# A change to a kernel

A Trainium2 kernel in raw Bass. Each change is traced through the code before it is run; then its result is given, and at the end why.

## The inputs

From the reference program:

~~~python
kernel_name = 'mk_gnn_preln_d1_gnn_r64_31dd4a'
_drawn_inputs = setup_inputs
def setup_inputs(seed: int=0):
    np.random.seed(seed)
    _w = jnp.asarray
    def _rec_inputs():
        import jax
        import jax.numpy as jnp
        _gk = jax.random.key(seed)
        x = -0.0005121 + 1.001 * jax.random.normal(jax.random.fold_in(_gk, 1), (100000, 32), jnp.float32)
        src = jax.random.randint(jax.random.fold_in(_gk, 2), (50000,), 0, 100000, jnp.int32)
        dst = jnp.minimum((100000 * jax.random.uniform(jax.random.fold_in(_gk, 3), (50000,)) ** 2.0).astype(jnp.int32), 99999)
        _o = jnp.argsort(dst, stable=True)
        src = src[_o]
        dst = dst[_o]
        edge_attr_2 = jax.random.uniform(jax.random.fold_in(_gk, 11), (50000, 2), jnp.float32, 0.0, 1)
        return (x, src, dst, edge_attr_2)
    x, src, dst, edge_attr_2 = _rec_inputs()
    def _L0_gnn_setup():
        import jax, jax.numpy as jnp
        import numpy as np
        N_NODES = 100000
        N_EDGES = 50000
        IN_CH = 32
        OUT_CH = 32
        DIM = 2
        KSIZE = 3
        def _basis(pseudo):
            p = jnp.clip(pseudo, 0.0, 1.0)
            grid = jnp.linspace(0.0, 1.0, KSIZE, dtype=p.dtype)
            dist = jnp.abs(p[:, :, None] - grid[None, None, :])
            b = jnp.maximum(1.0 - dist * (KSIZE - 1), 0.0)
            basis = jnp.einsum('ea,eb->eab', b[:, 0], b[:, 1])
            return basis.reshape(p.shape[0], -1)
        key = jax.random.key(seed)
        k1, k2, k3, k4, k5, k6 = jax.random.split(key, 6)
        x = jax.random.normal(k1, (N_NODES, IN_CH), dtype=jnp.float32)
        pseudo = jax.random.uniform(k2, (N_EDGES, DIM), dtype=jnp.float32)
        weight = jax.random.normal(k3, (KSIZE * KSIZE, IN_CH, OUT_CH), dtype=jnp.float32) / np.sqrt(IN_CH)
        root_w = jax.random.normal(k4, (OUT_CH, IN_CH), dtype=jnp.float32) / np.sqrt(IN_CH)
        root_b = jax.random.normal(k5, (OUT_CH,), dtype=jnp.float32) * 0.01
        edge_index = jax.random.randint(k6, (2, N_EDGES), 0, N_NODES, dtype=jnp.int64)
        return {'x': x, 'pseudo': pseudo, 'weight': weight, 'root_w': root_w, 'root_b': root_b, 'edge_index': edge_index}
    _L0_gnn_all = _L0_gnn_setup()
    _L0_gnn_in = {k: v for k, v in _L0_gnn_all.items() if k in ('weight', 'root_w', 'root_b')}
    del _L0_gnn_all
    return {'x': x, 'src': src, 'dst': dst, 'edge_attr_2': edge_attr_2, 'L0_gnn_weight': _L0_gnn_in['weight'], 'L0_gnn_root_w': _L0_gnn_in['root_w'], 'L0_gnn_root_b': _L0_gnn_in['root_b']}
def setup_inputs(seed=0):
    import zlib
    import numpy as np
    out = dict(_drawn_inputs(seed))
    spreads = {}
    factors = {'L0_gnn_root_b': 7.219}
    for name, (base, spread) in spreads.items():
        noise = np.random.default_rng([zlib.crc32(name.encode()), seed]).standard_normal(out[name].shape)
        drawn = base * np.exp(spread * noise) if base else spread * noise
        out[name] = jnp.asarray(drawn.astype(out[name].dtype))
    for name, factor in factors.items():
        out[name] = (out[name] * factor).astype(out[name].dtype)
    return out
~~~

## The kernel

This version passes the check below. Parts that the changes do not touch are left out, as marked.

~~~python
import math
from contextlib import ExitStack
import concourse.bass as bass
from concourse import mybir
F32 = mybir.dt.float32
I32 = mybir.dt.int32
ALU = mybir.AluOpType
ACT = mybir.ActivationFunctionType
AX_X = mybir.AxisListType.X
ds = bass.ds
P = 128
GT = 4
EARLY = 6
SLOTS = 6
MAP_SLOTS = 3
MAPS = 8
SECTIONS = ((0, 18, 2), (18, 40, 3), (40, 59, 4), (59, 76, 5), (76, 98, 6))
PAD_NODE = 1 << 20
EPS = 1e-5
RECIP_SHIFT = 14
CB = 16
RING = 18
DIRECT = 15
BIAS_LAG = 10
FRONT_PACE = 9 / 5
def chunk_steps(groups, chunks, blocks, edges, edges_in_group):
    fronts, closes = [], []
    for c in range(chunks):
        front = math.floor(FRONT_PACE * c)
        if c >= RING:
            front = max(front, closes[c - RING] + 4)
        if c:
            front = max(front, fronts[-1] + 1)
        fronts.append(front)
        past = [s for s in range(4, groups + 3) if low_bound(s - 3, blocks, edges, edges_in_group) >= CB * (c + 1) + 0.01]
        close = past[0] if past else groups + 3
        closes.append(max([close, front + 3] + [n + 1 for n in closes[-1:]]))
    return fronts, closes
def low_bound(g, blocks, edges, edges_in_group):
    return blocks * (max(g - 1, 0) * edges_in_group / edges) ** 2
def build_gnn(nc, x, src, dst, edge_attr, weight, root_w, root_b, out):
    N, C = x.shape
    E = src.shape[0]
    K = weight.shape[0]
    KS = 3
    D = edge_attr.shape[1]
    assert C == 32 and K == KS * KS and D == 2
    CW = C + 1
    NB = -(-N // P)
    EG = GT * P
    GRP = -(-E // EG)
    TILES = GRP * GT
# ... lines 53 to 55 left out
    MAX_WIN = max(win for _, _, win in SECTIONS)
    for _, _, win in SECTIONS:
        assert all(n // win == n * -(-(1 << RECIP_SHIFT) // win) >> RECIP_SHIFT for n in range(NB))
    CC = CB * C
    NCH = -(-NB // CB)
    LAST = NCH - 1
    AGG_B = max(NB + MAX_WIN - 1, NCH * CB)
    AGG_COLS = AGG_B * CW
    QUADS = CB // 4
# ... lines 65 to 67 left out
    fronts, closes = chunk_steps(GRP, NCH, N / P, E, EG)
    STEPS = closes[-1] + 1
    assert STEPS >= GRP + 3
    with ExitStack() as ctx:
        def sb(name, shape, dt=F32):
            return ctx.enter_context(nc.sbuf_tensor(name, shape, dt))
        def sem(name):
            return ctx.enter_context(nc.semaphore(name))
        bank = [ctx.enter_context(nc.psum_tensor(f"bank{i}", [P, 512], F32)) for i in range(8)]
        maps_dram = nc.dram_tensor("basis_maps", (GRP, GT, MAPS, P), F32).ap()
# ... lines 78 to 80 left out
        col_f = sb("col_f", [P, 1])
        eps = sb("eps", [P, 1])
        zero = sb("zero", [P, 1])
        src_idx = sb("src_idx", [P, TILES], I32)
        minus_plane = sb("minus_plane", [P, TILES])
        rel = sb("rel", [P, TILES])
        base_row = sb("base_row", [1, TILES], I32)
        sweeps_i = sb("sweeps_i", [1, 1], I32)
        w_bd = sb("w_bd", [P, K, P])
        root_t = sb("root_t", [P, P])
        center = sb("center", [P, P])
        quarter = sb("quarter", [P, C])
        bias = sb("bias", [P, C])
        xg_early = sb("xg_early", [P, EARLY, GT * C])
        MAP_PIECES = ((0, 32), (32, 96), (96, GRP))
        consts_made = sem("consts_made")
        pool_consts = sem("pool_consts")
        rows_padded = sem("rows_padded")
        dst_in = sem("dst_in")
        idx_in = sem("idx_in")
        idx_rows_in = sem("idx_rows_in")
        idx_made = sem("idx_made")
        psum_zero = sem("psum_zero")
        attr_in = sem("attr_in")
        attr_clipped = sem("attr_clipped")
        hats_made = sem("hats_made")
        maps_made = sem("maps_made")
        maps_out = [sem(f"maps_out{n}") for n in range(len(MAP_PIECES))]
        weights_in = sem("weights_in")
        weights_done = sem("weights_done")
        weights_placed = sem("weights_placed")
        root_in = sem("root_in")
        bias_in = sem("bias_in")
        step_done = sem("step_done")
        zeros_made = sem("zeros_made")
        agg_zero = sem("agg_zero")
        agg_zero_in = sem("agg_zero_in")
        tables_up = sem("tables_up")
        sweeps_made = sem("sweeps_made")
        range_up = sem("range_up")
        root_up = sem("root_up")
        early_in = [sem(f"early_in{g}") for g in range(EARLY)]
        CONSTS = 6 + 8 + 2 + 1
        TABLE_STEPS = 7
        def gather(rows, idx, landed):
            return nc.gpsimd.indirect_dma_start(
                out=rows, out_offset=None, in_=x,
                in_offset=bass.IndirectOffsetOnAxis(idx, 0)).then_inc(landed, 16)
        with ExitStack() as st:
            def tmp(name, shape, dt=F32):
                return st.enter_context(nc.sbuf_tensor(name, shape, dt))
# ... lines 132 to 137 left out
            blk_m = tmp("blk_m", [GRP, GT, P])
            pl_f = tmp("pl_f", [GRP, GT, P])
            maps_r = tmp("maps_r", [GRP, GT, MAPS, P])
            ZERO_ROW, ZERO_ROWS = 1024, 10
            zeros = tmp("zeros", [P, ZERO_ROW])
            w_c = tmp("w_c", [P, K, C])
            iota_i = tmp("iota_i", [P, P], I32)
            col_i = tmp("col_i", [P, 1], I32)
            root_bd = tmp("root_bd", [P, P])
            attr_r = tmp("attr_r", [GRP, EG * D])
            attr_c = tmp("attr_c", [GRP, EG * D])
            rel_f = tmp("rel_f", [GRP, GT, P])
            low = tmp("low", [GRP, GT])
            low_c = tmp("low_c", [GRP, GT])
            high = tmp("high", [GRP, GT])
            span = tmp("span", [GRP, GT])
            root_of_bound = tmp("root_of_bound", [P, 1])
            bound = tmp("bound", [P, 1])
            below = tmp("below", [P, 1])
# ... lines 157 to 167 left out
            DMA_END = ZERO_ROW * ZERO_ROWS
            ACT_CUTS = (DMA_END, DMA_END + 3000, DMA_END + 6800, DMA_END + 14200)
            DVE_CUTS = (DMA_END + 14200, AGG_COLS)
            def turned(table):
                return table[:].rearrange("g q (e t) -> g q t e", t=GT)
            def by_place(table):
                return table[:].rearrange("g q (t e) -> g q t e", t=GT)
            def group_major(row):
                return row.rearrange("p (q g) -> p g q", q=GT)
            MANY = full_groups // 16 * 16
            def load_tables(sp):
                def load_rows(rows, ints, landed):
                    sp.dma_start(rows[0:MANY, :], ints[0:MANY * EG].rearrange("(g e) -> g e", e=EG)).then_inc(landed, 16)
                    sp.dma_start(rows[MANY:full_groups, :],
                                 ints[MANY * EG:full_groups * EG].rearrange("(g e) -> g e", e=EG)).then_inc(landed, 16)
                    sp.dma_start(rows[full_groups:GRP, 0:tail_edges],
                                 ints[full_groups * EG:E].rearrange("(g e) -> g e", g=1)).then_inc(landed, 16)
                sp.wait_ge(rows_padded, 1)
                load_rows(dst_r[:].rearrange("g q p -> g (q p)"), dst, dst_in)
                sp.wait_ge(rows_padded, 3)
                load_rows(src_r[:], src, idx_rows_in)
                for q in range(4):
                    sp.dma_start(w_c[q * C:(q + 1) * C, :, :], weight.rearrange("k i o -> i k o")).then_inc(weights_in, 16)
                sp.wait_ge(consts_made, 3)
                for b in range(4):
                    sp.dma_start(root_bd[b * C:(b + 1) * C, b * C:(b + 1) * C], root_w).then_inc(root_in, 16)
                sp.dma_start(bias[:], root_b.rearrange("(a c) -> a c", a=1).broadcast_to([P, C])).then_inc(bias_in, 16)
                sp.wait_ge(maps_made, 2)
                for n, (g0, g1) in enumerate(MAP_PIECES):
                    sp.dma_start(maps_dram[g0:g1, :, :, :].rearrange("g q m p -> g (q m p)"),
                                 maps_r[g0:g1, :, :, :].rearrange("g q m p -> g (q m p)")).then_inc(maps_out[n], 16)
                sp.wait_ge(sweeps_made, 1)
                sp.wait_ge(idx_made, 1)
                sp.wait_ge(weights_placed, 4)
            def make_hats(act):
                act.dma_start(src_idx[:, 0:EARLY * GT].rearrange("p (g t) -> p g t", t=GT),
                              src[0:EARLY * EG].rearrange("(g p t) -> p g t", p=P, t=GT)).then_inc(idx_in, 16)
                act.wait_ge(rows_padded, 2)
                act.dma_start(attr_r[0:MANY, :],
                              edge_attr[0:MANY * EG, :].rearrange("(g e) d -> g (e d)", e=EG)).then_inc(attr_in, 16)
                act.dma_start(attr_r[MANY:full_groups, :],
                              edge_attr[MANY * EG:full_groups * EG, :].rearrange("(g e) d -> g (e d)", e=EG)
                              ).then_inc(attr_in, 16)
                act.dma_start(attr_r[full_groups:GRP, 0:tail_edges * D],
                              edge_attr[full_groups * EG:E, :].rearrange("(g e) d -> g (e d)", g=1)).then_inc(attr_in, 16)
                act.wait_ge(zeros_made, 1)
                act.dma_start(agg[:, 0:DMA_END].rearrange("p (n z) -> p n z", n=ZERO_ROWS),
                              zeros[:].unsqueeze(1).broadcast_to([P, ZERO_ROWS, ZERO_ROW])).then_inc(agg_zero_in, 16)
                act.wait_ge(consts_made, 1)
                def clear(n):
                    cols = slice(ACT_CUTS[n], ACT_CUTS[n + 1])
                    nc.scalar.copy(agg[:, cols], zero[:].broadcast_to([P, cols.stop - cols.start])).then_inc(agg_zero, 1)
                clear(0)
                act.wait_ge(attr_clipped, 1)
                one_attr = attr_c[:].rearrange("g (q e t d) -> g q t e d", q=GT, t=GT, d=D)
                for d in range(D):
                    for n, sign in enumerate((-1.0, 1.0)):
                        for q in range(GT):
                            last = nc.scalar.activation(
                                maps_r[:, q, 2 * d + n, :].rearrange("g (t e) -> g t e", t=GT), one_attr[:, q, :, :, d],
                                ACT.Relu, bias=-sign, scale=2 * sign)
                        last.then_inc(hats_made, 1)
                clear(1)
                act.wait_ge(weights_done, 2)
                act.wait_ge(consts_made, 6)
                for q in range(4):
                    rows = slice(q * C, (q + 1) * C)
                    nc.scalar.copy(w_bd[rows, :, rows], w_c[rows, :, :]).then_inc(weights_placed, 1)
                clear(2)
                act.wait_ge(sweeps_made, 1)
            def gather_early(pool):
                nc.gpsimd.iota(iota_i[:], pattern=[[1, P]], base=0, channel_multiplier=0).then_inc(pool_consts, 1)
                nc.gpsimd.iota(col_i[:], pattern=[[1, 1]], base=0, channel_multiplier=1).then_inc(pool_consts, 1)
                pool.wait_ge(idx_in, 16)
                for g in range(EARLY):
                    for t in range(GT):
                        gather(xg_early[:, g, t * C:(t + 1) * C], src_idx[:, g * GT + t:g * GT + t + 1], early_in[g])
                pool.wait_ge(sweeps_made, 1)
                pool.wait_ge(idx_made, 1)
            def make_tables(dve):
                done = [0]
                def step(ins):
                    done[0] += 1
                    ins.then_inc(step_done, 1)
                    dve.wait_ge(step_done, done[0])
# ... lines 253 to 267 left out
                nc.vector.tensor_copy(iota_row[:], iota_i[:]).then_inc(consts_made, 1)
                nc.vector.tensor_copy(col_f[:], col_i[:]).then_inc(consts_made, 1)
                nc.vector.memset(bank[7][:], 0.0).then_inc(psum_zero, 1)
                dve.wait_ge(consts_made, CONSTS - 1)
                nc.vector.tensor_scalar(ident[:], iota_row[:], col_f[:, 0:1], None, ALU.is_equal).then_inc(consts_made, 1)
                step(nc.vector.tensor_scalar(root_of_bound[:], col_f[:], -1.0, (N / P) ** 0.5 * EG / E, ALU.add, ALU.mult))
                step(nc.vector.tensor_tensor(bound[:], root_of_bound[:], root_of_bound[:], ALU.mult))
                nc.vector.tensor_scalar(below[:], bound[:], -1.0, None, ALU.add)
                def clear():
                    for at in range(DVE_CUTS[0], DVE_CUTS[1], 512):
                        end = min(at + 512, DVE_CUTS[1])
                        last = nc.vector.tensor_copy(agg[:, at:end], bank[7][:, 0:end - at])
                    last.then_inc(agg_zero, 1)
                dve.wait_ge(attr_in, 3 * 16)
                nc.vector.tensor_scalar(attr_c[:], attr_r[:], 0.0, 1.0, ALU.max, ALU.min).then_inc(attr_clipped, 1)
                dve.wait_ge(consts_made, CONSTS)
                step(nc.vector.tensor_tensor(center[:], center[:], ident[:], ALU.add))
# ... lines 285 to 303 left out
                for i in range(2):
                    nc.vector.tensor_tensor(maps_r[:, :, 4 + 2 * i:6 + 2 * i, :],
                                            maps_r[:, :, i:i + 1, :].broadcast_to([GRP, GT, 2, P]),
                                            maps_r[:, :, 2:4, :], ALU.mult).then_inc(maps_made, 1)
                dve.wait_ge(weights_in, 4 * 16)
                grid = w_c[:].rearrange("p (a b) o -> p a b o", a=KS)
# ... lines 310 to 312 left out
                for a in (0, 2):
                    nc.vector.tensor_tensor(grid[:, a, :, :], grid[:, a, :, :], grid[:, 1, :, :],
                                            ALU.subtract).then_inc(weights_done, 1)
                dve.wait_ge(root_up, 1)
                nc.vector.tensor_copy(root_t[:], bank[3][:, 0:P])
# ... lines 318 to 332 left out
                step(nc.vector.tensor_tensor(sweeps_f[:], widest[:], again[:], ALU.add))
                nc.vector.tensor_scalar(sweeps_i[:], sweeps_f[:], 1.0, None, ALU.add).then_inc(sweeps_made, 1)
                nc.vector.tensor_copy(base_row[:].rearrange("p (g q) -> p g q", q=GT),
                                      group_major(bank[5][0:1, 0:TILES]))
                dve.wait_ge(tables_up, 2)
                nc.vector.tensor_scalar(minus_plane[:].rearrange("p (g q) -> p g q", q=GT),
                                        group_major(bank[1][:, 0:TILES]), -1.0, None, ALU.mult)
                step(nc.vector.tensor_copy(rel[:].rearrange("p (g q) -> p g q", q=GT), group_major(bank[2][:, 0:TILES])))
                dve.wait_ge(tables_up, 3)
                nc.vector.tensor_copy(src_idx[:, EARLY * GT:].rearrange("p (g t) -> p g t", t=GT),
                                      bank[6][:, 0:TILES].rearrange("p (t g) -> p g t", t=GT)[:, EARLY:GRP, :]
                                      ).then_inc(idx_made, 1)
                dve.wait_ge(psum_zero, 1)
                clear()
                dve.wait_ge(sweeps_made, 1)
                dve.wait_ge(idx_made, 1)
            def turn_tables(pe):
                pe.wait_ge(consts_made, CONSTS)
                pe.wait_ge(root_in, 4 * 16)
                nc.tensor.transpose(bank[3][:, 0:P], root_bd[:], ident[:]).then_inc(root_up, 1)
                pe.wait_ge(step_done, TABLE_STEPS + 1)
                nc.tensor.transpose(bank[0][0:1, 0:GRP], early_tile[:], ident[0:GRP, 0:GRP])
                for i, row in ((5, low_c), (4, span)):
                    for q in range(GT):
                        last = nc.tensor.transpose(bank[i][0:1, q * GRP:(q + 1) * GRP], row[:, q:q + 1], ident[0:GRP, 0:GRP])
                last.then_inc(range_up, 1)
                for i, table in ((1, pl_f), (2, rel_f)):
                    for q in range(GT):
                        last = nc.tensor.transpose(bank[i][:, q * GRP:(q + 1) * GRP], table[:, q, :],
                                                   ident[0:GRP, 0:GRP])
                    last.then_inc(tables_up, 1)
                by_slot = src_f[:].rearrange("g (p t) -> g t p", t=GT)
                for t in range(GT):
                    last = nc.tensor.transpose(bank[6][:, t * GRP:(t + 1) * GRP], by_slot[:, t, :], ident[0:GRP, 0:GRP])
                last.then_inc(tables_up, 1)
                pe.wait_ge(idx_made, 1)
                pe.wait_ge(weights_placed, 4)
                pe.wait_ge(sweeps_made, 1)
            load_tables(nc.sync)
            make_hats(nc.scalar)
            gather_early(nc.gpsimd)
            make_tables(nc.vector)
            turn_tables(nc.tensor)
        with ExitStack() as st:
            def tmp(name, shape, dt=F32):
                return st.enter_context(nc.sbuf_tensor(name, shape, dt))
            node = [tmp(f"node{s}", [P, CC]) for s in range(RING)]
            nxt = tmp("nxt", [P, CC])
# ... lines 381 to 391 left out
            std = [tmp(f"std{s}", [P, GT]) for s in range(2)]
            rstd = [tmp(f"rstd{s}", [P, GT]) for s in range(2)]
            scaled = [tmp(f"scaled{s}", [P, GT, MAX_WIN]) for s in range(2)]
            onehot = [tmp(f"onehot{s}", [P, GT, P]) for s in range(2)]
            placed = [tmp(f"placed{s}", [P, GT, MAX_WIN, CW]) for s in range(2)]
            nrelu = tmp("nrelu", [P, CC])
            nstd = [tmp(f"nstd{s}", [P, P]) for s in range(2)]
            nrstd = [tmp(f"nrstd{s}", [P, CB]) for s in range(2)]
            deg = tmp("deg", [P, CB])
            ps_xc, ps_n, ps_msg, ps_root = bank[0][:, 0:P], bank[1], bank[3], bank[6]
            ps_var, ps_nvar, ps_nstd = bank[2][:, 0:GT], bank[2][:, P:2 * P], bank[0][:, P:2 * P]
            ps_win = [bank[4 + t // 2][:, t % 2 * 256:t % 2 * 256 + MAX_WIN * CW] for t in range(GT)]
            pv_rdeg, pv_mean = bank[7][:, 0:CB], bank[7][:, CB:CB + DIRECT * C]
            ORDER = (1, 7, 3, 5, 0, 2, 6, 8)
            MIDDLE = 4
            S = {n: sem(n) for n in (
                "mask_done", "turned", "xc_made", "sq_done", "relu_done", "var_made", "std_done", "rstd_done",
                "scaled_done", "spread_done", "msg_made", "count_done", "away_done", "onehot_done", "placed_done",
                "win_made", "win_added", "moved_on")}
            T = {n: sem("n_" + n) for n in (
# ... lines 412 to 418 left out
            def win_of(g):
                return next(win for g0, g1, win in SECTIONS if g0 <= g < g1)
            def mask_of(g):
                g0, win = next((g0, win) for g0, g1, win in SECTIONS if g0 <= g < g1)
                at = mask_at[g0] + (g - g0) * GT * win
                return mask[:, at:at + GT * win].rearrange("p (t w) -> p t w", t=GT)
            def masks_until(g):
                return sum(g0 <= g for g0, g1, win in SECTIONS)
            front = {s: c for c, s in enumerate(fronts)}
            back = {s + 1: c for c, s in enumerate(fronts)}
            summing = {s + 3: c for c, s in enumerate(fronts)}
            close = {s: c for c, s in enumerate(closes)}
            def backs_before(s):
                return sum(b < s for b in back)
            def biased_after(g):
                return [c for c, s in enumerate(fronts) if min(max(s + BIAS_LAG, EARLY), closes[c] - 1, GRP - 1) == g]
            def summed_before(s):
                return sum(at < s for at in summing)
            def dmas(c):
                return 2 if c == LAST else 1
            def dmas_of_slot(c):
                return sum(dmas(i) for i in range(c % RING, c + 1, RING))
            def blocks_view(a, c):
                blocks = last_blocks if c == LAST else CB
                return a[c * CC // C * P:(c * CB + blocks) * P, :].rearrange("(b p) c -> p b c", p=P)
            def node_view(c):
                blocks = last_blocks if c == LAST else CB
                return node[c % RING][:, 0:blocks * C].rearrange("p (b c) -> p b c", b=blocks)
            def node_tail():
                return node[LAST % RING][0:tail_nodes, last_blocks * C:(last_blocks + 1) * C]
            sweeps = nc.values_load(sweeps_i[0:1, 0:1], min_val=1, max_val=NB + 1)
            with nc.Fori(0, sweeps):
                with nc.Block() as block:
                    @block.gpsimd
                    def _(pool):
                        def add_bias(c):
                            pool.wait_ge(T["summed"], c + 1)
                            pool.wait_ge(bias_in, 16)
                            nodes = node[c % RING][:].rearrange("p (b c) -> p b c", b=CB)
                            nc.gpsimd.tensor_tensor(nodes, nodes, bias[:].unsqueeze(1).broadcast_to([P, CB, C]), ALU.add
                                                    ).then_inc(T["biased"], 1)
                        for g in range(EARLY, GRP):
                            slot = g % SLOTS
                            if g - SLOTS >= EARLY:
                                pool.wait_ge(S["turned"], g - SLOTS + 1)
                            for t in range(GT):
                                gather(xg[slot][:, t * C:(t + 1) * C], src_idx[:, g * GT + t:g * GT + t + 1], landed[slot])
                            for c in biased_after(g):
                                add_bias(c)
                    @block.sync
                    def _(sp):
                        def load_maps(g):
                            slot = g % MAP_SLOTS
                            for n, (g0, g1) in enumerate(MAP_PIECES):
                                if g == g0:
                                    sp.wait_ge(maps_out[n], 16)
                            if g >= MAP_SLOTS:
                                sp.wait_ge(S["spread_done"], g - MAP_SLOTS + 1)
                            for q in range(GT):
                                sp.dma_start(maps[slot][q * C:(q + 1) * C, :, :].rearrange("c m p -> c (m p)"),
                                             maps_dram[g, q:q + 1, :, :].rearrange("q m p -> q (m p)")
                                             .broadcast_to([C, MAPS * P])).then_inc(map_in[slot], 16)
                        def load_nodes(c):
                            slot = c % RING
                            if c >= RING:
                                sp.wait_ge(stored[slot], 16 * dmas_of_slot(c - RING))
                            elif c * CC >= 8 * EG:
                                for n in range(len(MAP_PIECES)):
                                    sp.wait_ge(maps_out[n], 16)
                                sp.wait_ge(agg_zero_in, 16)
                            sp.dma_start(node_view(c), blocks_view(x, c)).then_inc(x_in[slot], 16)
                            if c == LAST:
                                sp.dma_start(node_tail(), x[full_blocks * P:N, :]).then_inc(x_in[slot], 16)
                        def store_nodes(c):
                            slot = c % RING
                            sp.wait_ge(T["closed"], c + 1)
                            sp.wait_ge(T["last_closed"], c + 1)
                            sp.dma_start(blocks_view(out, c), node_view(c)).then_inc(stored[slot], 16)
                            if c == LAST:
                                sp.dma_start(out[full_blocks * P:N, :], node_tail()).then_inc(stored[slot], 16)
                        load_maps(0)
                        for s in range(-2, STEPS + 1):
                            if 0 <= s + 1 < GRP and s >= 0:
                                load_maps(s + 1)
                            if s - 1 in close:
                                store_nodes(close[s - 1])
                            if s + 2 in front:
                                load_nodes(front[s + 2])
                        for slot in range(RING):
                            sp.wait_ge(stored[slot], 16 * sum(dmas(c) for c in range(slot, NCH, RING)))
                    @block.vector
                    def _(dve):
                        def make_masks(n):
                            g0, g1, win = SECTIONS[n]
                            tiles = (g1 - g0) * GT
                            nc.vector.tensor_tensor(
                                mask[:, mask_at[g0]:mask_at[g0] + tiles * win].rearrange("p (t w) -> p t w", t=tiles),
                                rel[:, g0 * GT:g1 * GT].unsqueeze(2).broadcast_to([P, tiles, win]),
                                iota_row[:, 0:win].unsqueeze(1).broadcast_to([P, tiles, win]),
                                ALU.is_equal).then_inc(S["mask_done"], 1)
                        def turn(g):
                            if g < EARLY:
# ... lines 521 to 529 left out
                        def invert(g):
                            dve.wait_ge(S["std_done"], g + 1)
                            nc.vector.reciprocal(rstd[g % 2][:], std[g % 2][:]).then_inc(S["rstd_done"], 1)
                        def scale_mask(g):
                            wb = win_of(g)
                            dve.wait_ge(S["rstd_done"], g + 1)
                            dve.wait_ge(S["mask_done"], masks_until(g))
                            nc.vector.tensor_tensor(scaled[g % 2][:, :, 0:wb], mask_of(g),
                                                    rstd[g % 2][:].unsqueeze(2).broadcast_to([P, GT, wb]),
                                                    ALU.mult).then_inc(S["scaled_done"], 1)
                        def spread_rows(g):
                            dve.wait_ge(map_in[g % MAP_SLOTS], (g // MAP_SLOTS + 1) * 16 * GT)
# ... lines 542 to 548 left out
                        def place(g):
# ... lines 550 to 555 left out
                            nc.vector.tensor_tensor(
                                placed[g % 2][:, :, 0:wb, 0:C],
                                scaled[g % 2][:, :, 0:wb].unsqueeze(3).broadcast_to(shape),
                                ps_msg[:, 0:GT * C].rearrange("p (q c) -> p q c", q=GT).unsqueeze(2).broadcast_to(shape),
                                ALU.mult).then_inc(S["placed_done"], 1)
                        def window_starts(g):
                            _, values = nc.values_load_multi_w_load_instructions(
                                base_row[0:1, g * GT:(g + 1) * GT], engines=[dve.engine], min_val=0, max_val=NB - 1,
                                skip_runtime_bounds_check_because="made below NB")
                            return values
# ... lines 566 to 576 left out
                        blocks = lambda a, n: a.rearrange("p (b c) -> p b c", b=n)
                        def invert_nodes(c):
                            dve.wait_ge(T["std_up"], c + 1)
                            nc.vector.reciprocal(
                                nrstd[c % 2][:].rearrange("p (q b) -> p q b", q=QUADS),
                                ps_nstd.rearrange("p (q b) -> p q b", q=QUADS)[:, :, 0:4]).then_inc(T["rstd"], 1)
                        def scale_root(c):
                            dve.wait_ge(T["root"], c + 1)
                            dve.wait_ge(T["rstd"], c + 1)
                            product = blocks(ps_root[:], CB)
                            nc.vector.tensor_tensor(product, product, nrstd[c % 2][:].unsqueeze(2).broadcast_to([P, CB, C]),
                                                    ALU.mult).then_inc(T["part"], 1)
                        def add_root(c):
                            dve.wait_ge(T["part"], c + 1)
                            nc.vector.tensor_tensor(node[c % RING][:], node[c % RING][:], ps_root[:], ALU.add
                                                    ).then_inc(T["summed"], 1)
                        def sums_of(c):
                            return blocks(agg[:, c * CB * CW:(c + 1) * CB * CW], CB)
                        def degree(c, s):
                            dve.wait_ge(S["win_added"], min(s - 3, GRP) * GT)
                            if c:
                                dve.wait_ge(T["rdeg"], c)
                            nc.vector.tensor_scalar(deg[:], sums_of(c)[:, :, C], 1.0, None, ALU.max).then_inc(T["deg"], 1)
                        def invert_degree(c):
                            dve.wait_ge(T["deg"], c + 1)
                            if c:
                                dve.wait_ge(T["last_closed"], c)
                            nc.vector.reciprocal(pv_rdeg, deg[:]).then_inc(T["rdeg"], 1)
                        def mean_message(c):
                            dve.wait_ge(T["rdeg"], c + 1)
                            if c:
                                dve.wait_ge(T["closed"], c)
                            nc.vector.tensor_tensor(
                                blocks(pv_mean, DIRECT), sums_of(c)[:, 0:DIRECT, 0:C],
                                pv_rdeg[:, 0:DIRECT].unsqueeze(2).broadcast_to([P, DIRECT, C]), ALU.mult
                            ).then_inc(T["mean"], 1)
                            last = slice(DIRECT * C, CC)
                            dve.wait_ge(T["biased"], c + 1)
                            nc.vector.scalar_tensor_tensor(
                                out=node[c % RING][:, last], in0=sums_of(c)[:, DIRECT, 0:C], scalar=pv_rdeg[:, DIRECT:CB],
                                in1=node[c % RING][:, last], op0=ALU.mult, op1=ALU.add).then_inc(T["last_closed"], 1)
                        def add_mean(c):
                            nodes = node[c % RING]
                            dve.wait_ge(T["mean"], c + 1)
                            nc.vector.tensor_tensor(nodes[:, 0:DIRECT * C], nodes[:, 0:DIRECT * C], pv_mean, ALU.add
                                                    ).then_inc(T["closed"], 1)
                        for s in range(STEPS):
# ... lines 624 to 665 left out
                        for g0, g1, win in SECTIONS:
# ... lines 667 to 669 left out
                            nc.vector.tensor_scalar(base_row[:, cols], base_row[:, cols], float(win), float(NB - 1),
                                                    ALU.add, ALU.min).then_inc(S["moved_on"], 1)
                        dve.wait_ge(S["moved_on"], 2 * len(SECTIONS))
                    @block.scalar
                    def _(act):
                        def square(g):
                            act.wait_ge(S["xc_made"], g + 1)
                            if g >= 2:
                                act.wait_ge(S["var_made"], g - 1)
                            nc.scalar.activation(sq[g % 2][:], ps_xc, ACT.Square).then_inc(S["sq_done"], 1)
                        def rectify(g):
                            if g >= 2:
                                act.wait_ge(S["msg_made"], g - 1)
                            nc.scalar.activation(spread[g % 2][:, 0, :], ps_xc, ACT.Relu
                                                 ).then_inc(S["relu_done"], 1)
                        def deviation(g):
                            act.wait_ge(S["var_made"], g + 1)
                            if g >= 2:
                                act.wait_ge(S["rstd_done"], g - 1)
                            nc.scalar.activation(std[g % 2][:], ps_var, ACT.Sqrt, bias=eps[:, 0:1]
                                                 ).then_inc(S["std_done"], 1)
                        def count(g):
                            wb = win_of(g)
                            act.wait_ge(S["mask_done"], masks_until(g))
                            if g >= 2:
                                act.wait_ge(S["win_made"], (g - 1) * GT)
                            nc.scalar.copy(placed[g % 2][:, :, 0:wb, C:CW], mask_of(g).unsqueeze(3)
                                           ).then_inc(S["count_done"], 1)
                        def distances(g):
                            if g >= 2:
                                act.wait_ge(S["win_made"], (g - 1) * GT)
                            for t in range(GT):
                                at = g * GT + t
                                nc.scalar.activation(onehot[g % 2][:, t, :], iota_row[:], ACT.Square,
                                                     bias=minus_plane[:, at:at + 1]).then_inc(S["away_done"], 1)
                        def one_hot(g):
                            act.wait_ge(S["away_done"], (g + 1) * GT)
                            nc.scalar.activation(onehot[g % 2][:], onehot[g % 2][:], ACT.Relu, bias=1.0, scale=-1.0
                                                 ).then_inc(S["onehot_done"], 1)
                        def copy_turned(c):
                            act.wait_ge(T["xt"], c + 1)
                            if c:
                                act.wait_ge(T["var"], c)
                            nc.scalar.copy(nxt[:], ps_n[:]).then_inc(T["xt_out"], 1)
                        def square_nodes(c):
                            act.wait_ge(T["xc"], c + 1)
                            nc.scalar.activation(nxt[:], ps_n[:], ACT.Square).then_inc(T["sq"], 1)
                        def rectify_nodes(c):
                            if c:
                                act.wait_ge(T["root"], c)
                            nc.scalar.activation(nrelu[:], ps_n[:], ACT.Relu).then_inc(T["relu"], 1)
                        def deviation_nodes(c):
                            act.wait_ge(T["var"], c + 1)
                            if c >= 2:
                                act.wait_ge(T["std_up"], c - 1)
                            nc.scalar.activation(nstd[c % 2][:], ps_nvar, ACT.Sqrt, bias=eps[:, 0:1]).then_inc(T["std"], 1)
                        for s in range(STEPS):
                            new, mid = s < GRP, 0 <= s - 1 < GRP
# ... lines 728 to 745 left out
                    def _(pe):
                        def center_rows(g):
                            if g >= 1:
                                pe.wait_ge(S["spread_done"], g)
                                pe.wait_ge(S["relu_done"], g)
                            if g >= 3 and summed_before(g):
                                pe.wait_ge(T["rstd"], summed_before(g))
                            pe.wait_ge(S["turned"], g + 1)
                            nc.tensor.matmul(ps_xc, center[:], xt[g % 2][:], start=True, stop=True
                                             ).then_inc(S["xc_made"], 1)
                        def variance(g, s):
                            if g >= 1:
                                pe.wait_ge(S["std_done"], g)
                            if backs_before(s):
                                pe.wait_ge(T["std"], backs_before(s))
                            pe.wait_ge(S["sq_done"], g + 1)
                            nc.tensor.matmul(ps_var, sq[g % 2][:], quarter[:, 0:GT], start=True, stop=True
                                             ).then_inc(S["var_made"], 1)
                        def make_messages(g):
                            if g >= 1:
                                pe.wait_ge(S["placed_done"], g)
                            pe.wait_ge(S["relu_done"], g + 1)
                            pe.wait_ge(S["spread_done"], g + 1)
                            for n, k in enumerate((MIDDLE,) + ORDER):
                                last = nc.tensor.matmul(ps_msg[:, 0:GT * C], spread[g % 2][:, n, :], w_bd[:, k, :],
                                                        start=(n == 0), stop=(n == K - 1))
                            last.then_inc(S["msg_made"], 1)
                        def make_windows(g):
# ... lines 774 to 777 left out
                            for t in range(GT):
                                if g and t % 2 == 0:
                                    pe.wait_ge(S["win_added"], (g - 1) * GT + t + 2)
                                nc.tensor.matmul(ps_win[t][:, 0:win * CW], onehot[g % 2][:, t, :],
                                                 placed[g % 2][:, t, 0:win, :].rearrange("p w c -> p (w c)"),
                                                 start=True, stop=True).then_inc(S["win_made"], 1)
                        def turn_nodes(c):
                            pe.wait_ge(x_in[c % RING], 16 * dmas_of_slot(c))
                            if c:
                                pe.wait_ge(T["sq"], c)
# ... lines 788 to 792 left out
                        def center_nodes(c):
                            pe.wait_ge(T["xt_out"], c + 1)
                            nc.tensor.matmul(ps_n[:], center[:], nxt[:], start=True, stop=True).then_inc(T["xc"], 1)
                        def variance_nodes(c, s):
                            pe.wait_ge(S["std_done"], min(s + 1, GRP))
                            if c:
                                pe.wait_ge(T["std"], c)
# ... lines 800 to 804 left out
                        def turn_deviations(c):
                            pe.wait_ge(T["std"], c + 1)
                            nc.tensor.transpose(ps_nstd, nstd[c % 2][:], ident[:]).then_inc(T["std_up"], 1)
                        def root_product(c):
                            pe.wait_ge(T["relu"], c + 1)
                            if c:
                                pe.wait_ge(T["summed"], c)
                            for q in range(QUADS):
                                last = nc.tensor.matmul(ps_root[:, q * P:(q + 1) * P], nrelu[:, q * P:(q + 1) * P], root_t[:],
                                                        start=True, stop=True)
                            last.then_inc(T["root"], 1)
                        for s in range(STEPS):
                            if s - 1 in back:
                                if 1 <= s <= GRP:
                                    pe.wait_ge(S["spread_done"], s)
                                    pe.wait_ge(S["relu_done"], s)
                                if summed_before(s):
                                    pe.wait_ge(T["rstd"], summed_before(s))
                                turn_deviations(back[s - 1])
                            if s < GRP:
                                center_rows(s)
                            if 0 <= s - 1 < GRP:
                                make_messages(s - 1)
                            if s < GRP:
                                variance(s, s)
                            if s in front:
                                turn_nodes(front[s])
                            if 0 <= s - 2 < GRP:
                                make_windows(s - 2)
                            if s in back:
                                variance_nodes(back[s], s)
                                root_product(back[s])
                            if s in front:
# ... lines 838 to 843 left out
_INS = ['x', 'src', 'dst', 'edge_attr_2', 'L0_gnn_weight', 'L0_gnn_root_w', 'L0_gnn_root_b']
_OUTS = [((100000, 32), 'float32')]
def kernel(**inputs):
# ... lines 847 to 852 left out
    for name in _INS:
        a = _np.ascontiguousarray(inputs[name])
        arrays[f"in_{name}_dram"] = a
        args.append(nc.dram_tensor(f"in_{name}_dram", a.shape, _mybir.dt.from_np(a.dtype), kind="ExternalInput").ap())
    for i, (shape, dtype) in enumerate(_OUTS):
        dt = _mybir.dt.from_np(_np.dtype(dtype))
        args.append(nc.dram_tensor(f"out_{i}_dram", shape, dt, kind="ExternalOutput").ap())
# ... lines 860 to 863 left out
~~~

## The check

Each version is built for the chip and then run in the instruction-level simulator with its race detector on. The run must end, and the outputs must be finite and agree with the reference within bounds. A version can fail by a data race, a semaphore race, a deadlock, NaN or inf, wrong values, a read of memory that it has not written, or a refusal by the build. The simulator fills memory that was never written with NaN and refuses most reads of bytes that still belong to an earlier tile.

## Change 1, to the kernel above

~~~diff
--- before.py
+++ after.py
@@ -1,9 +1,9 @@
-import math
 from contextlib import ExitStack
 import concourse.bass as bass
 from concourse import mybir
 F32 = mybir.dt.float32
 I32 = mybir.dt.int32
+BF16 = mybir.dt.bfloat16
 ALU = mybir.AluOpType
 ACT = mybir.ActivationFunctionType
 AX_X = mybir.AxisListType.X
@@ -19,14 +19,13 @@
 EPS = 1e-5
 RECIP_SHIFT = 14
 CB = 16
-RING = 18
+RING = 10
 DIRECT = 15
-BIAS_LAG = 10
-FRONT_PACE = 9 / 5
+FRONT_PACE = 2
 def chunk_steps(groups, chunks, blocks, edges, edges_in_group):
     fronts, closes = [], []
     for c in range(chunks):
-        front = math.floor(FRONT_PACE * c)
+        front = FRONT_PACE * c
         if c >= RING:
             front = max(front, closes[c - RING] + 4)
         if c:
@@ -90,7 +89,8 @@
         root_t = sb("root_t", [P, P])
         center = sb("center", [P, P])
         quarter = sb("quarter", [P, C])
-        bias = sb("bias", [P, C])
+        ones = sb("ones", [3, P], BF16)
+        bias_parts = sb("bias_parts", [3, CC], BF16)
         xg_early = sb("xg_early", [P, EARLY, GT * C])
         MAP_PIECES = ((0, 32), (32, 96), (96, GRP))
         consts_made = sem("consts_made")
@@ -111,6 +111,7 @@
         weights_placed = sem("weights_placed")
         root_in = sem("root_in")
         bias_in = sem("bias_in")
+        bias_parted = sem("bias_parted")
         step_done = sem("step_done")
         zeros_made = sem("zeros_made")
         agg_zero = sem("agg_zero")
@@ -144,6 +145,12 @@
             iota_i = tmp("iota_i", [P, P], I32)
             col_i = tmp("col_i", [P, 1], I32)
             root_bd = tmp("root_bd", [P, P])
+            bias_r = tmp("bias_r", [3, C])
+            bias_1 = tmp("bias_1", [3, C], BF16)
+            bias_2 = tmp("bias_2", [3, C])
+            bias_3 = tmp("bias_3", [3, C], BF16)
+            minus_first = tmp("minus_first", [3, 1])
+            minus_second = tmp("minus_second", [3, 1])
             attr_r = tmp("attr_r", [GRP, EG * D])
             attr_c = tmp("attr_c", [GRP, EG * D])
             rel_f = tmp("rel_f", [GRP, GT, P])
@@ -191,7 +198,7 @@
                 sp.wait_ge(consts_made, 3)
                 for b in range(4):
                     sp.dma_start(root_bd[b * C:(b + 1) * C, b * C:(b + 1) * C], root_w).then_inc(root_in, 16)
-                sp.dma_start(bias[:], root_b.rearrange("(a c) -> a c", a=1).broadcast_to([P, C])).then_inc(bias_in, 16)
+                sp.dma_start(bias_r[:], root_b.rearrange("(a c) -> a c", a=1).broadcast_to([3, C])).then_inc(bias_in, 16)
                 sp.wait_ge(maps_made, 2)
                 for n, (g0, g1) in enumerate(MAP_PIECES):
                     sp.dma_start(maps_dram[g0:g1, :, :, :].rearrange("g q m p -> g (q m p)"),
@@ -344,6 +351,19 @@
                                       ).then_inc(idx_made, 1)
                 dve.wait_ge(psum_zero, 1)
                 clear()
+                dve.wait_ge(bias_in, 16)
+                nc.vector.memset(ones[:], 1.0)
+                step(nc.vector.tensor_copy(bias_1[:], bias_r[:]))
+                nc.vector.tensor_scalar(minus_first[:], col_f[0:3, :], 1.0, -1.0, ALU.min, ALU.mult)
+                nc.vector.tensor_scalar(minus_second[:], col_f[0:3, :], 2.0, -1.0, ALU.is_equal, ALU.mult)
+                step(nc.vector.tensor_tensor(bias_2[:], bias_r[:], bias_1[:], ALU.subtract))
+                step(nc.vector.tensor_copy(bias_3[:], bias_2[:]))
+                step(nc.vector.scalar_tensor_tensor(out=bias_r[:], in0=bias_1[:], scalar=minus_first[:, 0:1], in1=bias_r[:],
+                                                    op0=ALU.mult, op1=ALU.add))
+                step(nc.vector.scalar_tensor_tensor(out=bias_r[:], in0=bias_3[:], scalar=minus_second[:, 0:1], in1=bias_r[:],
+                                                    op0=ALU.mult, op1=ALU.add))
+                nc.vector.tensor_copy(bias_parts[:].rearrange("p (b c) -> p b c", b=CB),
+                                      bias_r[:].unsqueeze(1).broadcast_to([3, CB, C])).then_inc(bias_parted, 1)
                 dve.wait_ge(sweeps_made, 1)
                 dve.wait_ge(idx_made, 1)
             def turn_tables(pe):
@@ -368,6 +388,7 @@
                 pe.wait_ge(idx_made, 1)
                 pe.wait_ge(weights_placed, 4)
                 pe.wait_ge(sweeps_made, 1)
+                pe.wait_ge(bias_parted, 1)
             load_tables(nc.sync)
             make_hats(nc.scalar)
             gather_early(nc.gpsimd)
@@ -398,7 +419,7 @@
             nstd = [tmp(f"nstd{s}", [P, P]) for s in range(2)]
             nrstd = [tmp(f"nrstd{s}", [P, CB]) for s in range(2)]
             deg = tmp("deg", [P, CB])
-            ps_xc, ps_n, ps_msg, ps_root = bank[0][:, 0:P], bank[1], bank[3], bank[6]
+            ps_xc, ps_n, ps_msg, ps_root = bank[0][:, 0:P], bank[1], bank[3], bank[6][:]
             ps_var, ps_nvar, ps_nstd = bank[2][:, 0:GT], bank[2][:, P:2 * P], bank[0][:, P:2 * P]
             ps_win = [bank[4 + t // 2][:, t % 2 * 256:t % 2 * 256 + MAX_WIN * CW] for t in range(GT)]
             pv_rdeg, pv_mean = bank[7][:, 0:CB], bank[7][:, CB:CB + DIRECT * C]
@@ -430,8 +451,6 @@
             close = {s: c for c, s in enumerate(closes)}
             def backs_before(s):
                 return sum(b < s for b in back)
-            def biased_after(g):
-                return [c for c, s in enumerate(fronts) if min(max(s + BIAS_LAG, EARLY), closes[c] - 1, GRP - 1) == g]
             def summed_before(s):
                 return sum(at < s for at in summing)
             def dmas(c):
@@ -451,20 +470,12 @@
                 with nc.Block() as block:
                     @block.gpsimd
                     def _(pool):
-                        def add_bias(c):
-                            pool.wait_ge(T["summed"], c + 1)
-                            pool.wait_ge(bias_in, 16)
-                            nodes = node[c % RING][:].rearrange("p (b c) -> p b c", b=CB)
-                            nc.gpsimd.tensor_tensor(nodes, nodes, bias[:].unsqueeze(1).broadcast_to([P, CB, C]), ALU.add
-                                                    ).then_inc(T["biased"], 1)
                         for g in range(EARLY, GRP):
                             slot = g % SLOTS
                             if g - SLOTS >= EARLY:
                                 pool.wait_ge(S["turned"], g - SLOTS + 1)
                             for t in range(GT):
                                 gather(xg[slot][:, t * C:(t + 1) * C], src_idx[:, g * GT + t:g * GT + t + 1], landed[slot])
-                            for c in biased_after(g):
-                                add_bias(c)
                     @block.sync
                     def _(sp):
                         def load_maps(g):
@@ -583,12 +594,12 @@
                         def scale_root(c):
                             dve.wait_ge(T["root"], c + 1)
                             dve.wait_ge(T["rstd"], c + 1)
-                            product = blocks(ps_root[:], CB)
+                            product = blocks(ps_root, CB)
                             nc.vector.tensor_tensor(product, product, nrstd[c % 2][:].unsqueeze(2).broadcast_to([P, CB, C]),
                                                     ALU.mult).then_inc(T["part"], 1)
                         def add_root(c):
-                            dve.wait_ge(T["part"], c + 1)
-                            nc.vector.tensor_tensor(node[c % RING][:], node[c % RING][:], ps_root[:], ALU.add
+                            dve.wait_ge(T["biased"], c + 1)
+                            nc.vector.tensor_tensor(node[c % RING][:], node[c % RING][:], ps_root, ALU.add
                                                     ).then_inc(T["summed"], 1)
                         def sums_of(c):
                             return blocks(agg[:, c * CB * CW:(c + 1) * CB * CW], CB)
@@ -611,7 +622,7 @@
                                 pv_rdeg[:, 0:DIRECT].unsqueeze(2).broadcast_to([P, DIRECT, C]), ALU.mult
                             ).then_inc(T["mean"], 1)
                             last = slice(DIRECT * C, CC)
-                            dve.wait_ge(T["biased"], c + 1)
+                            dve.wait_ge(T["summed"], c + 1)
                             nc.vector.scalar_tensor_tensor(
                                 out=node[c % RING][:, last], in0=sums_of(c)[:, DIRECT, 0:C], scalar=pv_rdeg[:, DIRECT:CB],
                                 in1=node[c % RING][:, last], op0=ALU.mult, op1=ALU.add).then_inc(T["last_closed"], 1)
@@ -811,8 +822,11 @@
                                 pe.wait_ge(T["summed"], c)
                             for q in range(QUADS):
                                 last = nc.tensor.matmul(ps_root[:, q * P:(q + 1) * P], nrelu[:, q * P:(q + 1) * P], root_t[:],
-                                                        start=True, stop=True)
+                                                        start=(q == 0), stop=(q == QUADS - 1))
                             last.then_inc(T["root"], 1)
+                        def add_bias(c):
+                            pe.wait_ge(T["part"], c + 1)
+                            nc.tensor.matmul(ps_root, ones[:], bias_parts[:], start=False, stop=True).then_inc(T["biased"], 1)
                         for s in range(STEPS):
                             if s - 1 in back:
                                 if 1 <= s <= GRP:
@@ -825,6 +839,8 @@
                                 center_rows(s)
                             if 0 <= s - 1 < GRP:
                                 make_messages(s - 1)
+                            if s in summing:
+                                add_bias(summing[s])
                             if s < GRP:
                                 variance(s, s)
                             if s in front:
~~~

### Trace

1. Hunks in order.
- `math` goes and `BF16` comes. `RING` goes from 18 to 10, `FRONT_PACE` to 2, and `BIAS_LAG` goes.
- The persistent `bias` [P, C] gives way to `ones` [3, P] and `bias_parts` [3, 512], both BF16. The semaphore `bias_parted` is new.
- Six small tiles (`bias_r` to `minus_second`) enter the first-phase stack after `root_bd`.
- The bias DMA now lands in `bias_r`. DVE gains a splitting chain after `clear()`, and PE waits for `bias_parted`.
- `ps_root` becomes an AP. Pool's `add_bias` and `biased_after` go.
- `add_root` waits for `biased`, and the last-block update waits for `summed`.
- `root_product` uses `start` only at q 0. A PE `add_bias` into bank 6 runs at steps in `summing`.

2. Is the split arithmetic right? Partition 0 has `minus_first` 0, and partitions 1 and 2 have -1. `minus_second` is -1 on partition 2 only. With b1 = bf16(b) and b3 = bf16(b - b1), the rows of `bias_r` become b, b - b1 and b - b1 - b3. The final cast gives three BF16 parts whose sum is b to nearly fp32 precision. `ones` is all 1.0, so the K=3 matmul adds b to every partition, with 512 output columns in one bank. The values close.

3. Are the intermediates ordered on DVE? `bias_1`, `bias_2`, `bias_3` and both `bias_r` updates each pass through `step`. `minus_first` and `minus_second` are issued before the `bias_2` step, on a strict FIFO engine, and that step's increment is awaited before they are read. `ones` precedes the `bias_parted` increment by many instructions, and PE has `pe.wait_ge(bias_parted, 1)`. The extra `step_done` counts come after PE's threshold of 8, so that wait is still met. `bias_in` reaches 16 from one DMA, and DVE now waits for it.

4. Does the accumulation in bank 6 hold? At q 0 `start=True` clears the bank's written bits. Columns 128 to 511 then find clear bits and overwrite, after which all bits are set. `scale_root` rewrites the data in place. The Trainium skill (PSUM) says VectorE writes neither set nor clear the bits, so the `start=False` bias matmul adds onto the scaled product. The windows sit in banks 4 and 5, so nothing else in the loop opens a group in bank 6.

5. Do the waits of that pipeline form a cycle? For chunk 0, fronts is 0, back 1, summing 3. `root_product(0)` runs at s=1, DVE scales and increments `part`, PE at s=3 waits for `part` 1, and `add_root` waits for `biased` 1. `root_product(1)` at s=3 comes after `add_bias(0)` in PE order and waits for `summed` 1. In the middle, chunk 5 has front 10, back 11, summing 13, with the same shape. DVE's own step loop is left out, so where `scale_root` stands is not settled; no printed line shows a cycle. The last-block update waits for `summed` c+1, which implies the bias matmul has run. Removing Pool's add removes only `bias_in`, `summed` and `biased` uses that were moved.

6. What does `RING` 10 do to the layout? The second phase's stack reuses the bytes of the first phase's. Visible there: `blk_m` 512 columns, `pl_f` 512, `maps_r` 4·8·128 = 4096, `zeros` 1024. Lines 132 to 137, before them, are left out. The guard `elif c * CC >= 8 * EG` makes node loads from column 4096 wait for every `maps_out` and for `agg_zero_in`. That matches `maps_r` at columns 4096 to 8191 and `zeros` at 8192 to 9215. These two are the sources of asynchronous DMAs. Old ring: 18·512 = 9216 columns, ending exactly at the end of `zeros`, so only guarded node loads touched the range.

7. Which tile now covers that range? Ten nodes end at 5120, so `nxt` takes columns 5120 to 5631, inside `maps_r`. Tiles that follow it (lines 381 to 391, left out in part) also move down by 4096 columns, over the rest of `maps_r` and `zeros`.

8. Is the first write of `nxt` ordered after the reads of `maps_r`? SP issues three `maps_dram` stores, counted on `maps_out[0..2]`. In the loop `load_maps(0)` waits for `maps_out[0]` only; `maps_out[1]` is waited for at g=32. `load_nodes(0)` has c·CC = 0, so its guard does not apply. PE waits for `x_in[0]`, ACT waits for `T["xt"]` 1 and runs `nc.scalar.copy(nxt[:], ps_n[:])` over all 128 partitions. The only map store whose `maps_out` is waited for in that chain is piece 0, rows 0 to 31. Rows 32 to 97 belong to pieces 1 and 2. The first full wait is `load_nodes(8)`, with fronts[8] = 16, far later.

9. Could piece 0's semaphore, or queue order, stand for the others? The Trainium skill (DMA) says completion is not FIFO per issuing engine and names the completion semaphore as the ordering a kernel author has. An engine barrier at block entry would not count SP's outstanding DMA reads. ACT's step loop (lines 728 to 745) is not printed, so a hidden wait there cannot be excluded.

10. A second exposure: Pool's gathers into `xg` begin with g=6 and no `maps_out` wait. If `xg` is among the shifted tiles, the same race applies.

11. The new small tiles lie near column 9761. DVE uses them after `idx_made`, while SP's tail waits for `sweeps_made`, `idx_made` and `weights_placed`, not `bias_parted`. Whether a DMA-written tile covers them depends on left-out lines, so this stays open and adds to the same class.

12. Weighing: the arithmetic, the accumulation and the semaphores of the bias path look sound. The shrunk ring pulls `nxt` under `maps_r`, with no printed wait on `maps_out[1]` or `maps_out[2]` before its first write. The forecast is a data race at ACT's first `nxt` copy or an early write to a shifted tile. The doubt lies in the left-out lines that fix the layout and any extra wait.

Verdict before the run: it fails with a data race (chance of passing: 27 in 100).

### Result

The version failed with a data race.

~~~text
RaceCondition: Single-core race (core 0)
WRITE(xg0) without proper synchronization with prior op READ(maps_r) that updates maps_out0 to 16, but this WRITE only waited on maps_out0 >= 0. Both are SDMA packets (numbered per (queue, engine) ring, over the whole run, in the order their producers registered them): prior is packets on HWDGE queue of SP (qSPDynamicHW) engines 0,1,2,3,4,5,6,7,8,9,10,11,12,13,14,15 (#15 on engine 0); current is packets on SWDGE queue 0 (qPoolDynamic) engines 0,1,2,3,4,5,6,7,8,9,10,11,12,13,14,15 (#24 on engine 0): different DMA queues, and nothing but a waited semaphore orders packets across queues. Remedy: w [cut]
Prior Instruction I-68 :  SP DMACopy wait:S[maps_made]>=2 out=[dt.float32@basis_maps_set:[[4096, 32], [1, 4096]]] in=[dt.float32@maps_r_set:[[4096, 32], [1, 4096]]] queue=qSPDynamicHW mode=Copy oob_is_err=True cce_op=AluOpType.bypass single_packet=False ant_dge_precooked=True  update:S[maps_out0]+=16
Current Instruction I-372 :  PL DMACopy out=[dt.float32@xg0_set:[[128, 128], [1, 32]]] in=[dt.float32@in_x_dram_set:[[32, 100000], [1, 32]], dt.int32@src_idx_set+24:[[392, 128], [1, 1]], R[Pool_last_index_370]] queue=qPoolDynamic mode=Copy oob_is_err=True cce_op=AluOpType.bypass single_packet=False ant_dge_precooked=False  update:S[landed0]+=16
~~~

## Trying a fix

Step 10 found this: I-372, gathering into xg0, overwrites maps_r while I-68, whose completion is maps_out0, may read it. The patch gives steps 8 and 11 matching entry waits. Separately, fronts[24] and fronts[25] are 63 and 64, so root_product(25) at 65 awaits add_bias(24) at 66: deadlock.

~~~diff
--- before.py
+++ after.py
@@ -395,4 +395,10 @@
             make_tables(nc.vector)
             turn_tables(nc.tensor)
+            for engine in (nc.sync, nc.scalar, nc.gpsimd, nc.vector):
+                for stored_maps in maps_out:
+                    engine.wait_ge(stored_maps, 16)
+                engine.wait_ge(agg_zero_in, 16)
+                engine.wait_ge(weights_placed, 4)
+                engine.wait_ge(bias_parted, 1)
         with ExitStack() as st:
             def tmp(name, shape, dt=F32):
@@ -840,5 +846,5 @@
                             if 0 <= s - 1 < GRP:
                                 make_messages(s - 1)
-                            if s in summing:
+                            if s in summing and s - 1 not in back:
                                 add_bias(summing[s])
                             if s < GRP:
@@ -850,4 +856,6 @@
                             if s in back:
                                 variance_nodes(back[s], s)
+                                if s + 1 in summing:
+                                    add_bias(summing[s + 1])
                                 root_product(back[s])
                             if s in front:
~~~

Every engine that writes or issues writes to second-phase SBUF tiles first waits for the map stores, the zeroing DMA, ACT's reads of w_c and DVE's bias chain. All these increments precede the new waits, so no cycle arises there. With neighbouring fronts, add_bias now precedes the next root_product, once per chunk. The unprinted DVE order around scale_root, unprinted readers of first-phase tiles and the simulator's view of the reopened accumulation remain the risks. Chance of passing: 72 in 100.

The patched version stopped with an error in the simulator.

~~~text
RuntimeError: I-11740: start=False matmul into bank6 outside an open accumulation group in that PSUM bank (none started, already stopped, or the data belongs to another group): missing start=True?
~~~

### A second try, on top of the first

The first race is gone, and no deadlock was reported before this stop. Another fault that it hid now shows: I-11740 is a start=False matmul into bank6 without an open group. The message does not say which matmul it is. root_product opens the group at q 0 and gives stop at q == QUADS - 1; scale_root then rewrites ps_root, and add_bias multiplies with start=False after that stop. So the change's own flags put every add_bias outside a group, and I-11740 is likely one. Leaving the group open would have DVE read and rewrite unfinished data. A repair must give the bias its own complete group. The scaled product therefore goes into node first, then PE overwrites bank 6 with the bias, and add_root adds that; root_product's four products become complete groups again.

~~~diff
--- before.py
+++ after.py
@@ -604,4 +604,7 @@
                             nc.vector.tensor_tensor(product, product, nrstd[c % 2][:].unsqueeze(2).broadcast_to([P, CB, C]),
                                                     ALU.mult).then_inc(T["part"], 1)
+                            dve.wait_ge(T["part"], 2 * c + 1)
+                            nc.vector.tensor_tensor(node[c % RING][:], node[c % RING][:], ps_root, ALU.add
+                                                    ).then_inc(T["part"], 1)
                         def add_root(c):
                             dve.wait_ge(T["biased"], c + 1)
@@ -829,9 +832,9 @@
                             for q in range(QUADS):
                                 last = nc.tensor.matmul(ps_root[:, q * P:(q + 1) * P], nrelu[:, q * P:(q + 1) * P], root_t[:],
-                                                        start=(q == 0), stop=(q == QUADS - 1))
+                                                        start=True, stop=True)
                             last.then_inc(T["root"], 1)
                         def add_bias(c):
-                            pe.wait_ge(T["part"], c + 1)
-                            nc.tensor.matmul(ps_root, ones[:], bias_parts[:], start=False, stop=True).then_inc(T["biased"], 1)
+                            pe.wait_ge(T["part"], 2 * c + 2)
+                            nc.tensor.matmul(ps_root, ones[:], bias_parts[:], start=True, stop=True).then_inc(T["biased"], 1)
                         for s in range(STEPS):
                             if s - 1 in back:
~~~

No matmul into bank 6 depends on an open group any more. T["part"] rises twice per chunk: add_bias waits for 2c + 2, and the next scaling follows it through root_product and T["root"], so no later increment can satisfy that wait early. T["biased"] orders the two additions into node. The risks are an unprinted wait on T["part"], its unprinted reset between sweeps, and DVE's unprinted step order, which could still deadlock or race. Chance of passing: 73 in 100.

The patched version passed the check.

The run confirms that, with both tries applied, no race, deadlock or group error remains in the simulator; the patched version was not run on a chip. The entry waits cure the race, and SP's `load_maps(0)` now waits for all three pieces, so that overlap is given up. The waits on `weights_placed` rest on an unprinted layout. The bias is no longer accumulated in bank 6, and DVE gains an addition per chunk. "A repair must give the bias its own complete group" is too strong. By the written bits the change's accumulation in bank 6 was sound on a chip, so the second try answers only the simulator's group rule and repairs no fault that a chip would meet. It also rests on DVE's step order, which is in left-out lines. Nor was any hunk tested alone.

## Why change 1 failed

The Trainium skill (DMA: Bandwidth & Descriptors) decides the race: an earlier DMA's completion semaphore is what a later one has to wait for. The two DMAs here are on different queues, SP's and Pool's, so not even the order within one ring, where a later packet's write follows an earlier packet's read, covers the pair. Pool's path to its first gather waits for `idx_in`, `sweeps_made` and `idx_made`, and at g = 6 not even for `turned`. The kernel before the change was protected by layout: the nodes that covered `maps_r` sit behind the `maps_out` waits in `load_nodes`.

On a chip the gather could overwrite maps not yet stored, so harm is possible; nothing shown says which of the two finishes first.

The second fault follows the simulator's group check, as its message states it for this matmul: here the `start=False` matmul has to join a group that is still open in its bank. The change's `stop=(q == QUADS - 1)` closes it before `add_bias`. The message does not say whether I-11740 is an `add_bias` matmul or one of the products at q 1 to 3, which the change also gave `start=False`; the second try changed both, so the passing run does not tell them apart. The Trainium skill (PSUM) gives the chip another measure: the stop flag has no observable effect there, and what decides is the written bits, which DVE's scaling leaves set.

The trace in hindsight. Steps 6, 7 and 10 decided the race. The reported pair is step 10's; step 12 put ACT's `nxt` copy first and had the reported victim only as a second exposure. No run showed a race at `nxt`. Step 10 was conditional because the place of `xg` is in left-out lines; the message settles it. Steps 7 and 8 rested on the visible order of tiles.

Step 4 follows the written bits rightly for the chip, but it does not ask whether the group is still open after `stop` at q 3. The first try's run stopped at a `start=False` matmul into bank 6, so step 12's finding that the accumulation looks sound did not hold for the check.

Step 11's missing waits on `bias_parted` outside PE stayed open; the patched version adds them on SP, ACT, Pool and DVE, and no run shows whether they were needed.

Step 5 is false for the later chunks, and with it step 12's finding that the semaphores of the bias path look sound. From chunk 10 on, `closes[c - RING] + 4` can set the fronts. With closes[14] = 59 and closes[15] = 60, fronts[24] = 63 and fronts[25] = 64 are one step apart. `root_product(25)` at s = 65 then waits for `summed` 25, which needs `add_bias(24)` at s = 66 of the same PE stream. No run shows this deadlock: the race stopped the first run, and the patch removed it before the next. The patched version issues `add_bias(24)` at s = 65, just before `root_product(25)`.

To carry over. When a change shrinks a ring of buffers in a phase that reuses an earlier phase's memory, recompute where each later tile now lands, and check that its first write is ordered, directly or through other waits, after the completion semaphore of any DMA that may still use the old bytes. Recompute also the schedule that the ring's length sets, and check that the waits still close without a cycle where its steps become neighbours. For an accumulating matmul, check the written bits for the chip and, for this simulator, also that the group is still open.
